# A change to a kernel

A Trainium2 kernel in raw Bass. Each change is traced through the code before it is run; then its result is given, and at the end why.

## The inputs

The reference program's inputs, by name, type and shape:

~~~text
x: float32 [4, 256, 128]
ctx_1024: float32 [4, 256, 128]
mask_BxSxS2_bk1: bool [4, 256, 256]
L0_attn_w_kv_down: float32 [128, 128]
L0_attn_w_kv_up: float32 [128, 2048]
L0_attn_w_q: float32 [128, 1024]
L0_attn_w_out: float32 [1024, 128]
L0_xattn_Wq_c: float32 [128, 128]
L0_xattn_bq_c: float32 [128]
L0_xattn_Wk_s: float32 [128, 128]
L0_xattn_bk_s: float32 [128]
L0_xattn_Wv_s: float32 [128, 128]
L0_xattn_bv_s: float32 [128]
L0_xattn_Wq_s: float32 [128, 128]
L0_xattn_bq_s: float32 [128]
L0_xattn_Wk_c: float32 [128, 128]
L0_xattn_bk_c: float32 [128]
L0_xattn_Wv_c: float32 [128, 128]
L0_xattn_bv_c: float32 [128]
L0_xattn_Wg: float32 [128, 256]
L0_xattn_bg: float32 [128]
L0_ffn_wqkv: float32 [2, 128, 1536]
L0_ffn_q_scale: float32 [2, 64]
L0_ffn_k_scale: float32 [2, 64]
L0_ffn_wo: float32 [2, 512, 128]
L0_ffn_ln_g: float32 [2, 128]
L0_ffn_ln_b: float32 [2, 128]
L0_ffn_w1: float32 [2, 128, 682]
L0_ffn_b1: float32 [2, 682]
L0_ffn_w2: float32 [2, 341, 128]
L0_ffn_b2: float32 [2, 128]
L1_attn_ln_g: float32 [128]
L1_attn_ln_b: float32 [128]
L1_attn_W_in: float32 [512, 128]
L1_attn_conv_w: float32 [256, 4]
L1_attn_conv_b: float32 [256]
L1_attn_W_x: float32 [40, 256]
L1_attn_W_dt: float32 [256, 8]
L1_attn_dt_bias: float32 [256]
L1_attn_A_log: float32 [256, 16]
L1_attn_D: float32 [256]
L1_attn_W_out: float32 [128, 256]
L1_xattn_W_q: float32 [128, 128]
L1_xattn_b_q: float32 [128]
L1_xattn_W_k: float32 [128, 128]
L1_xattn_b_k: float32 [128]
L1_xattn_W_v: float32 [128, 128]
L1_xattn_b_v: float32 [128]
L1_xattn_W_out: float32 [128, 128]
L1_xattn_b_out: float32 [128]
L1_ffn_w1: float32 [512, 128]
L1_ffn_conv_w: float32 [512, 1, 3]
L1_ffn_conv_b: float32 [512]
L1_ffn_w2: float32 [128, 512]
L2_attn_in_proj_weight: float32 [384, 128]
L2_attn_in_proj_bias: float32 [384]
L2_attn_rel_pos_keys: float32 [33, 128]
L2_attn_out_w: float32 [128, 128]
L2_attn_out_b: float32 [128]
L2_xattn_wq: float32 [128, 128]
L2_xattn_bq: float32 [128]
L2_xattn_wk: float32 [128, 128]
L2_xattn_bk: float32 [128]
L2_xattn_wo: float32 [128, 128]
L2_xattn_bo: float32 [128]
L2_ffn_gate_w: float32 [8, 128]
L2_ffn_w_gate: float32 [8, 128, 176]
L2_ffn_w_up: float32 [8, 128, 176]
L2_ffn_w_down: float32 [8, 176, 128]
L2_ffn_sw_gate: float32 [128, 176]
L2_ffn_sw_up: float32 [128, 176]
L2_ffn_sw_down: float32 [176, 128]
L2_ffn_shared_gate_w: float32 [1, 128]
L3_attn_Wq: float32 [128, 128]
L3_attn_Wk: float32 [128, 128]
L3_attn_Wv: float32 [128, 128]
L3_attn_Wo: float32 [128, 128]
L3_attn_slopes: float32 [16]
L3_xattn_Wq: float32 [128, 1024]
L3_xattn_Wk: float32 [128, 1024]
L3_xattn_Wv: float32 [128, 1024]
L3_xattn_Wo: float32 [1024, 128]
L3_xattn_bo: float32 [128]
L3_ffn_shared_up: float32 [512, 128]
L3_ffn_shared_gate: float32 [512, 128]
L3_ffn_shared_down: float32 [128, 512]
L3_ffn_routed_up: float32 [7, 512, 128]
L3_ffn_routed_gate: float32 [7, 512, 128]
L3_ffn_routed_down: float32 [7, 128, 512]
L3_ffn_router_w: float32 [7, 128]
~~~

## The kernel

This version passes the check below. Parts that the changes do not touch are left out, as marked.

~~~python
import numpy as np
import concourse.bass as bass
from concourse import mybir
from contextlib import ExitStack
F32 = mybir.dt.float32
BF16 = mybir.dt.bfloat16
U8 = mybir.dt.uint8
ALU = mybir.AluOpType
ACT = mybir.ActivationFunctionType
AX = mybir.AxisListType
P = 128
B, S = 4, 256
T = B * S // P
NEG = -(2.0 ** 127)
EPS = 1e-5
LOGS = "natural_log_exp_and_others"
class Signal:
    def __init__(self, sem, before, per, iters):
        self.sem, self.before, self.per = sem, before, per
        self.last = before + per * iters
    def at(self, it, k, ahead=0):
        return it * self.per + (self.before + ahead * self.per + k)
class Signals:
    def __init__(self, ctx, nc):
        self.ctx, self.nc, self.sems, self.total = ctx, nc, {}, {}
# ... lines 26 to 29 left out
        before = self.total[name]
        self.total[name] += per * iters
        return Signal(self.sems[name], before, per, iters)
class Steps:
    def __init__(self, sem, totals, name):
        self.sem, self.totals, self.name = sem, totals, name
        self.before, self.k, self.it, self.loops, self.per = 0, 0, None, 0, 0
    def enter(self, it):
        self.before += self.k
        self.it, self.k = it, 0
        self.per = self.totals.get((self.name, self.loops), 1)
    def leave(self, iters, first=0):
# ... lines 42 to 45 left out
        self.it, self.k = None, 0
# ... lines 47 to 51 left out
    def link(self, eng, ins):
        ins.then_inc(self.sem, 1)
        self.k += 1
        eng.wait_ge(self.sem, self.value())
def keep_warm(c, pe, bank, n):
    for _ in range(n):
        pe.matmul(c.PS[:, bank, :], c.IDB[:, :], c.blank[:, :], start=True, stop=True, skip_group_check=True)
def two(ap):
    return ap.rearrange("p (a b) -> p a b", a=2)
class Core:
    def __init__(self, ctx, nc, totals):
        self.nc = nc
        self.sig = Signals(ctx, nc)
        def sb(name, shape, dt=F32):
            return ctx.enter_context(nc.sbuf_tensor(name, shape, dt))
        self.sb = sb
# ... lines 68 to 71 left out
        self.PS = ctx.enter_context(nc.psum_tensor("PS", [P, 8, 512], F32))
        self.bn = sb("bn", [P, T, 6])
        self.mv = sb("mv", [P, T, 2])
        self.ln = sb("ln", [P, T])
        self.rs = sb("rs", [P, T])
# ... lines 77 to 83 stand in the diff
        self.act = Steps(sems["act_step"], totals, "act")
        self.x_ready = self.sig("x_ready", 2, 1)
        self.x_tile = None
        self.arena_free = None
# ... lines 88 to 94 stand in the diff
            ap = ap.rearrange("p (a b c) -> p a b c", a=shape[0], b=shape[1])
# ... lines 96 to 100 left out
class LayerEnd:
    def __init__(self, c, z_ready, last=False, early=False, counted=0, reload=False, spare=3, turned=True):
        self.spare, self.turned = spare, turned and not last
        self.c, self.z_ready, self.last, self.reload = c, z_ready, last, reload
# ... lines 105 to 132 left out
    def tiles(self, v, g):
# ... lines 134 to 136 left out
        for n in range(a, b):
            v.tensor_scalar(c.X[:, n, :], c.Z[:, n, :], c.mv[:, n, 0:1], c.rs[:, n:n + 1],
                            ALU.subtract, ALU.mult).then_inc(self.x_tile.sem, 1)
# ... lines 140 to 146 left out
    def transposes(self, pe, g):
        c = self.c
        for n in range(*self.groups[g]) if self.turned else ():
            pe.wait_ge(self.x_tile.sem, self.x_tile.at(0, n + 1))
            ins = pe.transpose(c.PS[:, n // 4, (n % 4) * P:(n % 4) * P + P], c.X[:, n, :], c.ident)
            if n % 4 == 3:
                ins.then_inc(self.xt_ps.sem, 1)
    def early_stats(self, v):
        v.wait_ge(self.z_ready.sem, self.z_ready.at(B - 2, 1))
# ... lines 156 to 163 left out
    def scalar(self, a):
        c, g = self.c, len(self.groups) - 1
        if g == 1 and self.turned:
            a.wait_ge(self.xt_ps.sem, self.xt_ps.at(0, 1))
            a.activation(c.XT[:, 0:512], c.PS[:, 0, :], ACT.Copy).then_inc(self.x_next.sem, 1)
        self.root(a, g)
        if self.turned:
            a.wait_ge(self.xt_ps.sem, self.xt_ps.at(0, 2))
            a.activation(c.XT[:, 512:1024], c.PS[:, 1, :], ACT.Copy).then_inc(self.x_next.sem, 1)
# ... lines 173 to 181 left out
class Attention:
    H, D = 16, 64
    def __init__(self, c, wq, wk, wv, wo, wlat=None, causal=None, mask=None, bo=None):
# ... lines 185 to 189 left out
        self.N = n = 8 * B
# ... lines 191 to 202 left out
        self.z_ready = s("z_ready", 1)
# ... lines 204 to 221 left out
    def tensor(self, pe):
        c, PS = self.c, self.c.PS
# ... lines 224 to 228 left out
        def keys_queries(j, bank):
            b, p = divmod(j, 8)
            cols = slice(b * S, (b + 1) * S)
            pe.matmul(PS[:, bank, 0:256], self.wk[:, p * P:(p + 1) * P], src[:, cols], start=True, stop=True,
                      skip_group_check=True)
            pe.matmul(PS[:, bank, 256:512], self.wq[:, p * P:(p + 1) * P], c.XT[:, cols], start=True, stop=True,
                      skip_group_check=True).then_inc(self.kq_done.sem, 1)
# ... lines 236 to 259 left out
        def transposes(i):
            pe.wait_ge(self.pn_done.sem, self.pn_done.at(0, i + 1))
            if i == 0:
                pe.wait_ge(self.kq_ev.sem, self.kq_ev.at(0, 8))
            else:
                pe.wait_ge(self.pt_ev.sem, self.pt_ev.at(0, i))
            for r in range(2):
                for a, b in self.blocks:
                    ins = pe.transpose(PS[:, 4 + r, b:b + P], self.Pr[:, i % 3, r, a:a + P], c.ident)
            ins.then_inc(self.t_done.sem, 1)
# ... lines 270 to 340 left out
        c, PS = self.c, self.c.PS
# ... lines 342 to 379 left out
        c, PS = self.c, self.c.PS
# ... lines 381 to 411 left out
        def spread(i):
            v.wait_ge(self.t_done.sem, self.t_done.at(0, i + 1))
            if i >= 2:
                v.wait_ge(self.o_done.sem, self.o_done.at(0, i - 1))
            w = self.w
            v.tensor_copy(self.PT[:, i % 2, :, 0:w], PS[:, 4:6, 0:w]).then_inc(self.pt_ev.sem, 1)
# ... lines 418 to 463 left out
class NarrowAttention:
    H = 16
    def __init__(self, c, wq, wk, wv, wo, bq=None, bk=None, bv=None, bo=None, band=None, spare=None):
# ... lines 467 to 476 left out
        self.n, self.step = (144, 112) if band is not None else (256, 0)
# ... lines 478 to 496 left out
        self.z_ready = s("z_ready", 1)
# ... lines 498 to 504 left out
        at = 9216 + 16 * self.n + 2048
# ... lines 506 to 516 left out
        c, PS, n, step = self.c, self.c.PS, self.n, self.step
# ... lines 518 to 672 left out
        c, PS, n = self.c, self.c.PS, self.n
# ... lines 674 to 723 left out
        c, PS, n = self.c, self.c.PS, self.n
# ... lines 725 to 762 left out
        def normal(b, t, bank):
            v.wait_ge(self.u_done.sem, self.u_done.at(0, 2 * b + t + 1))
            src = PS[:, bank, :].rearrange("p (r g e) -> p r g e", r=4, g=4)
            ri = self.ri[:, t, :].rearrange("p (r g) -> p r g", r=4)
            c.dve.link(v, v.reciprocal(ri, src[:, :, :, 8]))
            v.tensor_tensor(self.ON[:, t, :].rearrange("p (g r d) -> p r g d", g=4, r=4), src[:, :, :, 0:8],
                            ri.unsqueeze(3).to_broadcast([P, 4, 4, 8]), ALU.mult).then_inc(self.n_ready.sem, 1)
# ... lines 770 to 869 left out
        self.c, self.E, self.full, self.rest = c, n_routed, full, rest
# ... lines 871 to 886 left out
        self.z_ready = self.add_done
# ... lines 888 to 903 left out
        c, PS = self.c, self.c.PS
# ... lines 905 to 942 left out
        c, PS = self.c, self.c.PS
# ... lines 944 to 956 left out
        c, PS = self.c, self.c.PS
# ... lines 958 to 1012 left out
            def add(e):
                v.wait_ge(self.eo_done.sem, self.eo_done.at(it, e + 1))
                if e >= 1:
                    v.wait_ge(self.add_done.sem, self.add_done.at(it, e))
                for t in range(self.NT):
                    n = it * self.NT + t
                    z = c.Z[:, bass.ds(n, 1), :]
                    r = c.X[:, bass.ds(n, 1), :] if e == 0 else z
                    ins = v.scalar_tensor_tensor(z, PS[:, 4 + e % 2, t * P:(t + 1) * P].unsqueeze(1),
                                                 self.comb[:, bass.ds(n, 1), e], r, ALU.mult, ALU.add)
                ins.then_inc(self.add_done.sem, 1)
# ... lines 1024 to 1042 left out
        self.c, self.w1, self.w2, self.cw, self.cb = c, w1, w2, cw, cb
# ... lines 1044 to 1061 left out
        self.z_ready = s("z_ready", 1)
# ... lines 1063 to 1065 left out
        self.ab = t(1024, 2)
# ... lines 1067 to 1083 left out
        c, PS = self.c, self.c.PS
# ... lines 1085 to 1128 left out
        c, PS = self.c, self.c.PS
# ... lines 1130 to 1158 left out
        c, PS = self.c, self.c.PS
# ... lines 1160 to 1236 left out
        self.y_ready = s("y_ready", 1)
        self.y_done = s("y_done", 1)
        self.z_ready = s("z_ready", 1)
        t = c.take
        self.XB, self.CB = t(0, 256), t(256, 256)
# ... lines 1242 to 1245 left out
        self.G, self.D, self.Y = t(4608, 256), t(4864, 256), t(5120, 256)
# ... lines 1247 to 1249 left out
        c, PS = self.c, self.c.PS
# ... lines 1251 to 1319 left out
        c, PS = self.c, self.c.PS
# ... lines 1321 to 1356 left out
        c, PS = self.c, self.c.PS
# ... lines 1358 to 1416 left out
class FourTokenAttention:
    def __init__(self, c, win, bin_, relk, wout, bout):
        self.c, self.win, self.bin, self.relk, self.wout, self.bout = c, win, bin_, relk, wout, bout
# ... lines 1420 to 1432 left out
        self.z_ready = s("z_ready", 1, 1)
# ... lines 1434 to 1443 left out
        c, PS = self.c, self.c.PS
# ... lines 1445 to 1466 left out
    def scalar(self, a):
        c, PS = self.c, self.c.PS
        a.wait_ge(self.sh_ready.sem, self.sh_ready.at(0, 1))
        a.activation(self.sc, self.sc, ACT.Exp).then_inc(self.e_ready.sem, 1)
        for i in range(2):
            a.wait_ge(self.at_done.sem, self.at_done.at(0, i + 1))
            a.activation(self.AT[:, i * 512:(i + 1) * 512], PS[:, i, :], ACT.Copy).then_inc(self.at_ev.sem, 1)
# ... lines 1474 to 1480 left out
    def vector(self, v):
        c, PS = self.c, self.c.PS
# ... lines 1483 to 1526 left out
        for i in range(2):
# ... lines 1528 to 1531 left out
            ins = v.tensor_tensor(z, z, self.bout.unsqueeze(1).to_broadcast([P, 4, P]), ALU.add)
        ins.then_inc(self.z_ready.sem, 1)
        v.wait_ge(self.z_ready.sem, self.z_ready.at(0, 1))
# ... lines 1535 to 1544 stand in the diff
        self.wk_ready, self.a_ready, self.pad_ready = s("wk_ready", 1, 1), s("a_ready", 1, 1), s("pad_ready", 1, 1)
        self.var_ready, self.rs_ready = s("var_ready", 2, 1), s("rs_ready", 2, 1)
# ... lines 1547 to 1559 stand in the diff
        t = c.take
# ... lines 1561 to 1711 stand in the diff
    def scalar(self, a):
        c, PS = self.c, self.c.PS
        a.activation(self.A, self.alog, ACT.Exp).then_inc(self.a_ready.sem, 1)
# ... lines 1715 to 1718 left out
        def normal(k, bank, b, m):
            a.wait_ge(self.xn_done.sem, self.xn_done.at(0, k + 1))
            a.activation(self.XNT[:, b:b + m, 3:259], PS[:, bank, 0:m * 256].rearrange("p (b s) -> p b s", b=m),
                         ACT.Identity, bias=self.b, scale=self.g).then_inc(self.xn_ev.sem, 1)
        def silus(b):
            if b >= 2:
                a.wait_ge(self.y_ready.sem, self.y_ready.at(0, b - 1))
            for j in range(2):
                s = slice(j * 256, j * 256 + 256)
                a.wait_ge(self.uz_done.sem, self.uz_done.at(0, 3 * b + (j + 1 if b == 0 else 2)))
                ins = a.activation(self.u[:, b % 2, s], PS[:, self.bank(b, j), s], ACT.Silu, bias=self.cb[:, j:j + 1], scale=1.0)
            ins.then_inc(self.us_ready.sem, 1)
            a.wait_ge(self.uz_done.sem, self.uz_done.at(0, 3 * b + 3))
# ... lines 1732 to 1739 stand in the diff
                s = slice(j * 256, j * 256 + 256)
                ins = a.activation(self.ab[:, s], PS[:, 1, s], ACT.Abs, bias=self.bdt[:, j:j + 1], scale=1.0)
            ins.then_inc(self.ab_ready.sem, 1)
            for j in range(2):
                s = slice(j * 256, j * 256 + 256)
                ins = a.activation(self.rl[:, s], PS[:, 1, s], ACT.Relu, bias=self.bdt[:, j:j + 1], scale=1.0)
            ins.then_inc(self.rl_ready.sem, 1)
            a.wait_ge(self.ab_ready.sem, self.ab_ready.at(0, b + 1))
# ... lines 1748 to 1808 stand in the diff
            c.dve.link(v, ins)
# ... lines 1810 to 1818 left out
        for k, (i, j) in enumerate(((0, 2), (2, T))):
            v.wait_ge(self.rs_ready.sem, self.rs_ready.at(0, k + 1))
            refine(link, v, c.rs[:, i:j], c.mv[:, i:j, 1], EPS, c.rt[:, i:j])
            for n in range(i, j):
                v.tensor_scalar(self.XN[:, n, :], c.X[:, n, :], c.mv[:, n, 0:1], c.rs[:, n:n + 1],
# ... lines 1824 to 1841 stand in the diff
            v.wait_ge(self.c_done.sem, self.c_done.at(0, g + 1))
# ... lines 1843 to 1866 stand in the diff
            if b == B - 1 and n == 13:
                self.end.tiles(v, 0)
        outputs(self.G - 1)
        gate(B - 1)
        finish(B - 1)
        v.wait_ge(self.z_ready.sem, self.z_ready.at(B - 1, 1))
    def gpsimd(self, g):
# ... lines 1874 to 1897 stand in the diff
    inv = (f(1.0) / f(10000.0) ** (half / f(64))).astype(f)
    t = np.arange(S, dtype=f)
    fr = t[:, None] * inv[None, :]
    fr = np.concatenate([fr, fr], -1).astype(f)
# ... lines 1902 to 1908 left out
def local_masks():
    i, j = np.arange(64)[:, None], np.arange(P)[None, :]
    first = np.where(j <= i, 0.0, NEG)
# ... lines 1912 to 1914 left out
class LocalLayers:
    KEYS = (0, 0, 64, 128)
    HID = (P, P, 85)
    N = 2 * B
    def __init__(self, c, layers, tables, maskb, spare):
# ... lines 1920 to 1933 left out
        self.tr_done = s("tr_done", 4 * n, 1)
# ... lines 1935 to 1946 left out
        self.z_ready = s("z_ready", 1)
# ... lines 1948 to 1976 left out
    def tensor(self, pe):
        c, PS = self.c, self.c.PS
# ... lines 1979 to 2003 left out
        def turn(n, i):
# ... lines 2005 to 2015 left out
        def scores(n, k):
# ... lines 2017 to 2025 left out
            for w in range(4):
                for r in range(2):
                    rows = slice(64 * r, 64 * r + 64)
                    ins = pe.matmul(PS[rows, k % 2, w * P:(w + 1) * P], self.QT[rows, k, w * 64:w * 64 + 64],
                                    self.KT[rows, k, self.KEYS[w]:self.KEYS[w] + P], start=False, stop=True,
                                    skip_group_check=True)
            ins.then_inc(self.s_done.sem, 1)
        def transposes(n, k):
            g = 4 * n + k
            pe.wait_ge(self.pn_done.sem, self.pn_done.at(0, g + 1))
            if g:
                pe.wait_ge(self.o_ev.sem, self.o_ev.at(0, g))
            for w in range(4):
                ins = pe.transpose(PS[:, 2, w * P:(w + 1) * P], self.Pr[:, g % 3, w * P:(w + 1) * P], c.ident)
            ins.then_inc(self.t_done.sem, 1)
        def values(n, k):
# ... lines 2042 to 2044 left out
            for w in range(4):
                for r in range(2):
                    h = k * P + 64 * r
                    ins = pe.matmul(PS[64 * r:64 * r + 64, 2, w * 64:w * 64 + 64],
                                    self.V[:, n % 2 * 3 + self.KEYS[w] // 64, h:h + 64],
                                    self.PT[:, g % 2, w * P + 64 * r:w * P + 64 * r + 64], start=True, stop=True,
                                    skip_group_check=True)
# ... lines 2052 to 2072 left out
        def normal(n):
            pe.wait_ge(self.n_ready.sem, self.n_ready.at(0, n + 1))
            if 0 < n <= B:
                pe.wait_ge(self.x2_ready.sem, self.x2_ready.at(0, n))
            elif n:
                pe.wait_ge(self.z_ready.sem, self.z_ready.at(n - B - 1, 1))
            for t in range(2):
                ins = pe.transpose(PS[:, 6, t * P:(t + 1) * P], self.HN[:, n % 2 * 2 + t, :], c.ident)
            ins.then_inc(self.n_done.sem, 1)
# ... lines 2082 to 2170 left out
        c, PS = self.c, self.c.PS
# ... lines 2172 to 2212 left out
        def normal(n):
            layer = self.layers[n // B]
            a.wait_ge(self.n_done.sem, self.n_done.at(0, n + 1))
            a.activation(self.HNT, PS[:, 6, 0:256], ACT.Identity, bias=layer["lb"], scale=layer["lg"])\
                .then_inc(self.n_ev.sem, 1)
# ... lines 2218 to 2283 left out
        c, PS = self.c, self.c.PS
# ... lines 2285 to 2329 left out
        def spread(n, k):
            g = 4 * n + k
            v.wait_ge(self.t_done.sem, self.t_done.at(0, g + 1))
            if g >= 2:
                v.wait_ge(self.o_done.sem, self.o_done.at(0, g - 1))
            v.tensor_copy(self.PT[:, g % 2, :], PS[:, 2, :]).then_inc(self.pt_ev.sem, 1)
# ... lines 2336 to 2350 left out
        def normal(n):
            v.wait_ge(self.rs_ready.sem, self.rs_ready.at(0, n + 1))
            refine(link, v, self.rs2, self.mv2.rearrange("p (t k) -> p t k", k=2)[:, :, 1], EPS, c.rt[:, 0:2])
            for t in range(2):
                ins = v.tensor_scalar(self.HN[:, n % 2 * 2 + t, :], PS[:, 3, t * P:(t + 1) * P],
                                      self.mv2[:, 2 * t:2 * t + 1], self.rs2[:, t:t + 1], ALU.subtract, ALU.mult)
            ins.then_inc(self.n_ready.sem, 1)
# ... lines 2358 to 2447 left out
        def add(n, i):
            g.wait_ge(self.ab_done.sem, self.ab_done.at(0, 4 * n + i + 1))
            g.tensor_tensor(self.QA[:, i, :], self.QA[:, i, :], self.QB[:, i % 2, :], ALU.add)\
                .then_inc(self.qk_sum.sem, 1)
# ... lines 2452 to 2502 left out
def chunks(w):
    return w.reshape(-1, P, w.shape[-1]).transpose(1, 0, 2)
# ... lines 2505 to 2526 left out
def weights(w):
# ... lines 2528 to 2566 left out
    l2a = [("L2a_win", w["L2_attn_in_proj_weight"].T), ("L2a_bin", over(w["L2_attn_in_proj_bias"])),
# ... lines 2568 to 2578 stand in the diff
           ("local", local_masks().reshape(P, 512))]
    for d in range(2):
        b1 = np.zeros((2, 384), np.float32)
# ... lines 2582 to 2593 left out
    table, at = {}, 0
# ... lines 2595 to 2603 left out
def build(nc, dram, tables, totals, names):
    with ExitStack() as ctx:
        c = Core(ctx, nc, totals)
        packs = {k: c.sb(f"w_{k}", [P, dram[k].shape[1]]) for k in tables if k != "first"}
# ... lines 2608 to 2613 left out
        def W(name):
            for k, table in tables.items():
                if name in table:
                    o, shape = table[name]
                    ap = packs[k][0:shape[0], o:o + int(np.prod(shape[1:]))]
                    if len(shape) == 3:
                        ap = ap.rearrange("p (a b) -> p a b", a=shape[1])
                    if len(shape) == 4:
                        ap = ap.rearrange("p (a b c) -> p a b c", a=shape[1], b=shape[2])
# ... lines 2623 to 2628 stand in the diff
                return
            eng.wait_ge(loaded["ctx"], 16)
            eng.wait_ge(loaded["mask"], 16)
            eng.wait_ge(loaded[stage.region], 16)
        c.wait_weights = wait_weights
# ... lines 2634 to 2641 stand in the diff
            "L0x": lambda: TwoWay(c, W("L0x_w"), W("L0x_bq"), W("L0x_bk"), W("L0x_bv"), W("L0x_wg"), W("L0x_bg")),
            "L1f": lambda: BitLinear(c, W("L1f_w1"), W("L1f_w2"), W("L1f_cw"), W("L1f_cb")),
            "L2a": lambda: FourTokenAttention(c, W("L2a_win"), W("L2a_bin"), W("L2a_rel"), W("L2a_wout"), W("L2a_bout")),
            "L3a": lambda: NarrowAttention(c, W("L3a_wq"), W("L3a_wk"), W("L3a_wv"), W("L3a_wo"),
# ... lines 2646 to 2659 left out
        for i, n in enumerate(names):
# ... lines 2661 to 2664 left out
            s.end = LayerEnd(c, s.z_ready, last=i == len(names) - 1, early=isinstance(s, (Attention, NarrowAttention, LocalLayers, Mamba)),
                             counted=s.ITERS if isinstance(s, Experts) else 0,
                             reload=isinstance(s, (Mamba, BitLinear, Experts)), spare=2 if isinstance(s, Mamba) else 3,
                             turned=names[i + 1:i + 2] != ["L1a"])
# ... lines 2669 to 2673 left out
        def _(sp):
            sp.dma_start(packs["consts"][:, :], dram["consts"]).then_inc(loaded["consts"], 16)
            sp.dma_start(c.X[:, :, :], dram["x"].rearrange("(t p) d -> p t d", p=P)).then_inc(loaded["x"], 16)
            if "L0" in names[0]:
                n = tables["first"]["L0x_w"][0]
                sp.dma_start(packs["first"][:, 0:n], dram["first"][:, 0:n]).then_inc(loaded["L0a"], 16)
            sp.dma_start(c.CT[:, :], dram["ctxT"]).then_inc(loaded["ctx"], 16)
            if "L0" in names[0]:
                sp.dma_start(packs["first"][:, n:], dram["first"][:, n:]).then_inc(loaded["first"], 16)
            sp.dma_start(mask[:, :, :], dram["mask"].rearrange("(t p) k -> p t k", p=P)).then_inc(loaded["mask"], 16)
            sp.dma_start(packs["rest"][:, :], dram["rest"]).then_inc(loaded["rest"], 16)
# ... lines 2685 to 2704 left out
        def _(v):
# ... lines 2706 to 2711 stand in the diff
                if not isinstance(s, LayerEnd):
# ... lines 2713 to 2715 left out
        def _(a):
            a.preload_act_table_set(LOGS)
            a.wait_ge(x_loaded_tr.sem, 2)
            a.activation(c.XT[:, 512:1024], c.PS[:, 1, :], ACT.Copy).then_inc(start_x.sem, 1)
# ... lines 2720 to 2755 left out
~~~

## The check

Each version is built for the chip and then run in the instruction-level simulator with its race detector on. The run must end, and the outputs must be finite and agree with the reference within bounds. A version can fail by a data race, a semaphore race, a deadlock, NaN or inf, wrong values, a read of memory that it has not written, or a refusal by the build. The simulator fills memory that was never written with NaN and refuses most reads of bytes that still belong to an earlier tile. The race detector takes semaphore waits and drains, with what follows from them, as order. Queue order serves between TensorE's matmuls and transposes, except in the row-tile case below; on another engine it does not order a compute instruction's write after an earlier compute instruction's read, whatever the distance. It also counts as data races, when nothing orders them, two engines on one PSUM bank and 32-partition quadrant, reads included; two matmuls from different row tiles of one tiling mode into one bank and quadrant; and two Pool instructions in which different Q7 cores both read or both write the same 16 partitions, the cores being counted from each operand's start partition. A wait on an engine's compute instruction covers its earlier compute instructions. Most reads of SBUF or PSUM bytes last written under another tensor's name are refused, padding included.

## Change 1, to the kernel above

~~~diff
--- before.py
+++ after.py
@@ -77,7 +77,7 @@
         self.rt = sb("rt", [P, T])
         self.IDB = sb("IDB", [P, P], BF16)
         self.blank = sb("blank", [P, 512], BF16)
-        self.arena = sb("arena", [P, 17600])
+        self.arena = sb("arena", [P, 17408])
         self.small = sb("small", [P, 256])
         sems = {n: ctx.enter_context(nc.semaphore(n)) for n in ("dve_step", "act_step")}
         self.dve = Steps(sems["dve_step"], totals, "dve")
@@ -88,7 +88,7 @@
     def take(self, start, *shape):
         n = int(np.prod(shape))
         ap = self.arena[:, start:start + n]
-        assert start + n <= 17600
+        assert start + n <= 17408
         if len(shape) == 2:
             ap = ap.rearrange("p (a b) -> p a b", a=shape[0])
         if len(shape) == 3:
@@ -1535,10 +1535,10 @@
 class Mamba:
     N = 16
     G = 16 * B
-    def __init__(self, c, g, b, win, cwb, cb, wdc, wB, wdt, bdt, alog, Ddiag, wout, onehot):
+    def __init__(self, c, g, b, win, cwb, cb, wdbc, wdt, bdt, alog, Ddiag, wout, onehot):
         self.c, self.g, self.b, self.win, self.cb = c, g, b, win, cb
         self.WK = cwb
-        self.wdc, self.wB, self.wdt, self.bdt, self.alog, self.Ddiag = wdc, wB, wdt, bdt, alog, Ddiag
+        self.wdbc, self.wdt, self.bdt, self.alog, self.Ddiag = wdbc, wdt, bdt, alog, Ddiag
         self.wout, self.onehot = wout, onehot
         self.x_tile = c.x_tile
         s, G = c.sig, self.G
@@ -1547,13 +1547,13 @@
         self.xn_ready, self.xn_done, self.xn_ev = s("xn_ready", T, 1), s("xn_done", 3, 1), s("xn_ev", 3, 1)
         self.uz_done = s("uz_done", 3 * B, 1)
         self.us_ready, self.sz_ready = s("us_ready", B, 1), s("sz_ready", B, 1)
-        self.dc_done, self.dc_ev, self.bt_ev = s("dc_done", B, 1), s("dc_ev", B, 1), s("bt_ev", B, 1)
+        self.dc_done, self.dc_ev = s("dc_done", B, 1), s("dc_ev", B, 1)
+        self.part_step = s("part_step", 7 * B, 1)
         self.dt_done, self.ab_ready, self.rl_ready = s("dt_done", B, 1), s("ab_ready", B, 1), s("rl_ready", B, 1)
         self.ex_ready, self.lw_ready = s("ex_ready", B, 1), s("lw_ready", B, 1)
         self.chain_step = s("chain_step", 5 * B, 1)
-        self.tr_done, self.tr_ev = s("tr_done", B, 1), s("tr_ev", B, 1)
-        self.diag_ready = s("diag_ready", G // 4, 1)
-        self.da_ready, self.db_done, self.c_done = s("da_ready", G, 1), s("db_done", G, 1), s("c_done", G, 1)
+        self.b_done, self.bs_ready, self.db_ready = s("b_done", G, 1), s("bs_ready", G, 1), s("db_ready", G, 1)
+        self.da_ready, self.c_done = s("da_ready", G, 1), s("c_done", G, 1)
         self.sc_ready, self.hc_ready, self.acc_done = s("sc_ready", G, 1), s("hc_ready", G, 1), s("acc_done", G, 1)
         self.y_ready, self.o_done = s("y_ready", B, 1), s("o_done", B, 1)
         self.z_ready = s("z_ready", 1)
@@ -1561,151 +1561,134 @@
         self.XN = t(0, T, P)
         self.XNT = t(1024, B, 259)
         self.u, self.sz = t(2060, 2, 512), t(3084, 2, 512)
-        self.CB, self.BT = t(4108, 2, 256), t(4620, 2, 32)
-        self.ab, self.rl, self.lw, self.ex = t(4684, 512), t(5196, 512), t(5708, 512), t(6220, 512)
-        self.dt, self.dtu = t(6732, 2, 512), t(7756, 512)
-        self.dtuT = t(8268, 2, 2, 256)
-        self.diag = t(9292, 24, P)
-        self.dA = t(12364, 4, 512)
-        self.h, self.hC = t(14412, 2, 512), t(15436, 3, 512)
-        self.y = t(16972, 512)
-        self.r = t(0, 512)
+        self.DBC, self.BC = t(4108, 2, 256), t(4620, 256).bitcast(BF16).rearrange("p (b s) -> p b s", b=2)
+        self.rest = t(4876, 256)
+        self.ab, self.rl, self.lw, self.ex = t(5132, 512), t(5644, 512), t(6156, 512), t(6668, 512)
+        self.dt, self.dtu = t(7180, 2, 512), t(8204, 512)
+        self.bs, self.dB = t(8716, 4, 256), t(9740, 4, 512)
+        self.h, self.hC = t(11788, 2, 512), t(12812, 3, 512)
+        self.y = t(14348, 512)
+        self.r = t(14860, 512)
         self.A = alog
+    def decay(self, g):
+        return self.c.PS[:, (2, 3, 7)[g % 3], :]
     def bank(self, b, j):
         return 6 if b == 0 and j else 0
     def tensor(self, pe):
         c, PS = self.c, self.c.PS
-        def transposes(first, n, bank, warm):
+        def transposes(first, n, bank):
             for k in range(n):
                 pe.wait_ge(self.xn_ready.sem, self.xn_ready.at(0, first + k + 1))
                 ins = pe.transpose(PS[:, bank, k * P:(k + 1) * P], self.XN[:, first + k, :], c.ident)
             ins.then_inc(self.xn_done.sem, 1)
-            keep_warm(c, pe, 5, warm)
-        def inputs(b, part):
-            if part == 0:
+        def inputs(b, part, taps):
+            if part == 0 and taps[0] == 0:
                 if b == 0:
                     pe.wait_ge(self.wk_ready.sem, self.wk_ready.at(0, 1))
                     pe.wait_ge(self.pad_ready.sem, self.pad_ready.at(0, 1))
                 else:
-                    pe.wait_ge(self.tr_ev.sem, self.tr_ev.at(0, b))
+                    pe.wait_ge(self.dc_ev.sem, self.dc_ev.at(0, b))
                 pe.wait_ge(self.xn_ev.sem, self.xn_ev.at(0, 1 if b == 0 else 2 if b < 3 else 3))
-            if part < 2:
-                for k in range(4):
-                    ins = pe.matmul(PS[:, self.bank(b, part), part * 256:part * 256 + 256], self.WK[:, k, part * P:(part + 1) * P],
-                                    self.XNT[:, b, k:k + 256], start=(k == 0), stop=(k == 3), skip_group_check=True)
-            else:
-                if b:
-                    pe.wait_ge(self.rl_ready.sem, self.rl_ready.at(0, b))
-                for j in range(2):
-                    ins = pe.matmul(PS[:, 1, j * 256:j * 256 + 256], self.win[:, (2 + j) * P:(3 + j) * P],
-                                    self.XNT[:, b, 3:259], start=True, stop=True, skip_group_check=True)
+            for k in taps:
+                ins = pe.matmul(PS[:, self.bank(b, part), part * 256:part * 256 + 256],
+                                self.WK[:, k, part * P:(part + 1) * P], self.XNT[:, b, k:k + 256],
+                                start=(k == 0), stop=(k == 3), skip_group_check=True)
+            if taps[-1] == 3:
+                ins.then_inc(self.uz_done.sem, 1)
+        def gates(b):
+            if b:
+                pe.wait_ge(self.rl_ready.sem, self.rl_ready.at(0, b))
+            for j in range(2):
+                ins = pe.matmul(PS[:, 1, j * 256:j * 256 + 256], self.win[:, (2 + j) * P:(3 + j) * P],
+                                self.XNT[:, b, 3:259], start=True, stop=True, skip_group_check=True)
             ins.then_inc(self.uz_done.sem, 1)
         def selections(b):
             pe.wait_ge(self.us_ready.sem, self.us_ready.at(0, b + 1))
-            u = self.u[:, b % 2, :]
             for j in range(2):
-                pe.matmul(PS[0:48, 0, 0:256], self.wdc[:, j, :], u[:, j * 256:j * 256 + 256],
+                ins = pe.matmul(PS[0:104, 0, 0:256], self.wdbc[:, j, :], self.u[:, b % 2, j * 256:j * 256 + 256],
                                 start=(j == 0), stop=(j == 1), skip_group_check=True)
-            for t in range(2):
-                for j in range(2):
-                    ins = pe.matmul(PS[:, 0, 256 + t * 16:272 + t * 16], u[:, j * 256 + t * P:j * 256 + t * P + P],
-                                    self.wB[:, j, :], start=(j == 0), stop=(j == 1), skip_group_check=True)
             ins.then_inc(self.dc_done.sem, 1)
         def steps(b):
             pe.wait_ge(self.dc_ev.sem, self.dc_ev.at(0, b + 1))
             pe.wait_ge(self.sz_ready.sem, self.sz_ready.at(0, b + 1))
             for j in range(2):
-                ins = pe.matmul(PS[:, 1, j * 256:j * 256 + 256], self.wdt[0:8, j * P:(j + 1) * P],
-                                self.CB[0:8, b % 2, :], start=True, stop=True, skip_group_check=True)
+                ins = pe.matmul(PS[:, 1, j * 256:j * 256 + 256], self.wdt[96:104, j * P:(j + 1) * P],
+                                self.DBC[96:104, b % 2, :], start=True, stop=True, skip_group_check=True)
             ins.then_inc(self.dt_done.sem, 1)
-        def turn(b):
-            pe.wait_ge(self.chain_step.sem, self.chain_step.at(0, 5 * b + 5))
-            pe.wait_ge(self.bt_ev.sem, self.bt_ev.at(0, b + 1))
-            for t in range(2):
-                for j in range(2):
-                    ins = pe.transpose(PS[:, 0, t * 256 + j * P:t * 256 + j * P + P],
-                                       self.dtu[:, j * 256 + t * P:j * 256 + t * P + P], c.ident)
-            ins.then_inc(self.tr_done.sem, 1)
-        def drive(g):
+        def spread_b(g):
             b, n = divmod(g, self.N)
             if n == 0:
-                pe.wait_ge(self.tr_ev.sem, self.tr_ev.at(0, b + 1))
-            if n % 4 == 0:
-                pe.wait_ge(self.diag_ready.sem, self.diag_ready.at(0, g // 4 + 1))
+                pe.wait_ge(self.part_step.sem, self.part_step.at(0, 7 * b + 7))
             if g == 0:
-                pe.wait_ge(self.xn_ev.sem, self.xn_ev.at(0, 1))
-            elif g == 1:
                 pe.wait_ge(self.xn_ev.sem, self.xn_ev.at(0, 2))
             else:
-                pe.wait_ge(self.sc_ready.sem, self.sc_ready.at(0, g - 1))
-            for t in range(2):
-                for j in range(2):
-                    ins = pe.matmul(PS[:, 2 + g % 2, j * 256 + t * P:j * 256 + t * P + P],
-                                    self.dtuT[:, b % 2, t, j * P:(j + 1) * P], self.diag[:, g % 12 * 2 + t, :],
-                                    start=True, stop=True, skip_group_check=True)
-            ins.then_inc(self.db_done.sem, 1)
-        def spread(g):
+                pe.wait_ge(self.bs_ready.sem, self.bs_ready.at(0, g))
+            if b and n == 9:
+                pe.wait_ge(self.z_ready.sem, self.z_ready.at(b - 1, 1))
+            pe.matmul(PS[:, 5, 0:256], self.onehot[0:96, n:n + 1].to_broadcast([96, P]),
+                      self.BC[0:96, b % 2, :], start=True, stop=True).then_inc(self.b_done.sem, 1)
+        def spread_c(g):
             b, n = divmod(g, self.N)
+            if n == 0:
+                pe.wait_ge(self.part_step.sem, self.part_step.at(0, 7 * b + 7))
             if g == 0:
                 pe.wait_ge(self.xn_ev.sem, self.xn_ev.at(0, 3))
-            if n == 0:
-                pe.wait_ge(self.dc_ev.sem, self.dc_ev.at(0, b + 1))
-            if g >= 2:
-                pe.wait_ge(self.hc_ready.sem, self.hc_ready.at(0, g - 1))
-            pe.matmul(PS[:, 4 + g % 2, 0:256], self.onehot[32:48, n:n + 1].to_broadcast([16, P]),
-                      self.CB[32:48, b % 2, :], start=True, stop=True).then_inc(self.c_done.sem, 1)
+            else:
+                pe.wait_ge(self.hc_ready.sem, self.hc_ready.at(0, g))
+            pe.matmul(PS[:, 4, 0:256], self.onehot[0:96, 16 + n:17 + n].to_broadcast([96, P]),
+                      self.BC[0:96, b % 2, :], start=True, stop=True).then_inc(self.c_done.sem, 1)
         def add(g):
             b, n = divmod(g, self.N)
-            bank = 6 + b % 2
-            if n == 0 and b >= 2:
-                pe.wait_ge(self.z_ready.sem, self.z_ready.at(b - 2, 1))
+            if b and n == 0:
+                pe.wait_ge(self.y_ready.sem, self.y_ready.at(0, b))
             pe.wait_ge(self.hc_ready.sem, self.hc_ready.at(0, g + 1))
-            pe.matmul(PS[:, bank, :], c.ident, self.hC[:, g % 3, :], start=(n == 0), stop=(n == self.N - 1),
+            pe.matmul(PS[:, 6, :], c.ident, self.hC[:, g % 3, :], start=(n == 0), stop=(n == self.N - 1),
                       skip_group_check=True).then_inc(self.acc_done.sem, 1)
             if n == 0:
                 for j in range(2):
-                    pe.matmul(PS[:, bank, j * 256:j * 256 + 256], self.Ddiag[:, j, :],
+                    pe.matmul(PS[:, 6, j * 256:j * 256 + 256], self.Ddiag[:, j, :],
                               self.u[:, b % 2, j * 256:j * 256 + 256], start=False, stop=False, skip_group_check=True)
         def outputs(b):
+            g = min(self.N * (b + 1) + 9, self.G)
             pe.wait_ge(self.y_ready.sem, self.y_ready.at(0, b + 1))
+            pe.wait_ge(self.bs_ready.sem, self.bs_ready.at(0, g))
             for t in range(2):
                 for j in range(2):
-                    ins = pe.matmul(PS[:, 6 + b % 2, t * P:(t + 1) * P],
-                                    self.y[:, j * 256 + t * P:j * 256 + t * P + P],
+                    ins = pe.matmul(PS[:, 5, t * P:(t + 1) * P], self.y[:, j * 256 + t * P:j * 256 + t * P + P],
                                     self.wout[:, j, :], start=(j == 0), stop=(j == 1), skip_group_check=True)
             ins.then_inc(self.o_done.sem, 1)
-        transposes(0, 2, 2, 4)
-        inputs(0, 0)
-        inputs(0, 1)
-        inputs(0, 2)
-        transposes(2, 4, 3, 0)
-        transposes(6, 2, 4, 2)
+        transposes(0, 2, 4)
+        for bank in (2, 3, 7):
+            keep_warm(c, pe, bank, 1)
+        for part in range(2):
+            inputs(0, part, (0, 1, 2, 3))
+        gates(0)
+        transposes(2, 4, 5)
+        transposes(6, 2, 4)
         selections(0)
-        keep_warm(c, pe, 5, 2)
+        keep_warm(c, pe, 3, 4)
         steps(0)
-        keep_warm(c, pe, 5, 36)
-        turn(0)
-        drive(0)
-        spread(0)
+        keep_warm(c, pe, 3, 16)
+        for g in range(5):
+            spread_b(g)
         for i in range(self.G):
             b, n = divmod(i, self.N)
-            if i + 1 < self.G:
-                drive(i + 1)
-                spread(i + 1)
-            if i >= 2:
-                add(i - 2)
-            if b and n == 4:
+            spread_c(i)
+            if i:
+                add(i - 1)
+            if i + 5 < self.G:
+                spread_b(i + 5)
+            if b and n == 3:
                 outputs(b - 1)
             if b + 1 < B:
-                if n < 3:
-                    inputs(b + 1, n)
-                if n == 6:
+                if n < 4:
+                    inputs(b + 1, n // 2, (0, 1) if n % 2 == 0 else (2, 3))
+                if n == 4:
+                    gates(b + 1)
+                if n == 7:
                     selections(b + 1)
                 if n == 8:
                     steps(b + 1)
-                if n == 13:
-                    turn(b + 1)
-        add(self.G - 2)
         add(self.G - 1)
         self.end.transposes(pe, 0)
         outputs(B - 1)
@@ -1732,8 +1715,7 @@
             a.activation(self.sz[:, b % 2, :], PS[:, 1, :], ACT.Silu).then_inc(self.sz_ready.sem, 1)
         def selections(b):
             a.wait_ge(self.dc_done.sem, self.dc_done.at(0, b + 1))
-            a.activation(self.CB[0:48, b % 2, :], PS[0:48, 0, 0:256], ACT.Copy).then_inc(self.dc_ev.sem, 1)
-            a.activation(self.BT[:, b % 2, :], PS[:, 0, 256:288], ACT.Copy).then_inc(self.bt_ev.sem, 1)
+            a.activation(self.DBC[0:104, b % 2, :], PS[0:104, 0, 0:256], ACT.Copy).then_inc(self.dc_ev.sem, 1)
         def logs(b):
             a.wait_ge(self.dt_done.sem, self.dt_done.at(0, b + 1))
             for j in range(2):
@@ -1748,61 +1730,76 @@
             a.activation(self.ex, self.ab, ACT.Exp, scale=-1.0).then_inc(self.ex_ready.sem, 1)
             a.wait_ge(self.ex_ready.sem, self.ex_ready.at(0, b + 1))
             a.activation(self.lw, self.ex, ACT.Ln, bias=c.one, scale=1.0).then_inc(self.lw_ready.sem, 1)
-        def turned(b):
-            a.wait_ge(self.tr_done.sem, self.tr_done.at(0, b + 1))
-            a.activation(self.dtuT[:, b % 2, :, :], PS[:, 0, :].rearrange("p (t d) -> p t d", t=2), ACT.Copy)\
-                .then_inc(self.tr_ev.sem, 1)
+        def b_copy(g):
+            a.wait_ge(self.b_done.sem, self.b_done.at(0, g + 1))
+            if g >= 4:
+                a.wait_ge(self.db_ready.sem, self.db_ready.at(0, g - 3))
+            a.activation(self.bs[:, g % 4, :], PS[:, 5, 0:256], ACT.Copy).then_inc(self.bs_ready.sem, 1)
         def decays(g):
             b, n = divmod(g, self.N)
             if n == 0:
                 a.wait_ge(self.chain_step.sem, self.chain_step.at(0, 5 * b + 4))
-            if g >= 4:
-                a.wait_ge(self.sc_ready.sem, self.sc_ready.at(0, g - 3))
+            if g >= 3:
+                a.wait_ge(self.sc_ready.sem, self.sc_ready.at(0, g - 2))
             for j in range(2):
-                ins = a.activation(self.dA[:, g % 4, j * 256 + 1:j * 256 + 256],
+                ins = a.activation(self.decay(g)[:, j * 256 + 1:j * 256 + 256],
                                    self.dt[:, b % 2, j * 256 + 1:j * 256 + 256], ACT.Exp,
                                    scale=self.A[:, j * 16 + n:j * 16 + n + 1])
             ins.then_inc(self.da_ready.sem, 1)
-        normal(0, 2, 0, 1)
+        normal(0, 4, 0, 1)
         silus(0)
-        normal(1, 3, 1, 2)
+        normal(1, 5, 1, 2)
         normal(2, 4, 3, 1)
         selections(0)
         logs(0)
+        b_copy(0)
+        b_copy(1)
         for g in range(self.G):
             b, n = divmod(g, self.N)
-            if g == 0:
-                decays(0)
-                turned(0)
-            else:
-                decays(g)
-            if n == 1 and b:
-                turned(b)
+            decays(g)
+            if g + 2 < self.G:
+                b_copy(g + 2)
             if b + 1 < B:
-                if n == 6:
+                if n == 7:
                     silus(b + 1)
-                if n == 8:
+                if n == 9:
                     selections(b + 1)
-                if n == 10:
+                if n == 11:
                     logs(b + 1)
             elif n == 10:
                 self.end.root(a, 0)
-    def chain(self, eng, b):
-        step = 5 * b
-        eng.wait_ge(self.ex_ready.sem, self.ex_ready.at(0, b + 1))
-        eng.tensor_scalar(self.r, self.ex, 1.0, 1.0, ALU.add, ALU.subtract).then_inc(self.chain_step.sem, 1)
-        eng.wait_ge(self.chain_step.sem, self.chain_step.at(0, step + 1))
-        eng.tensor_tensor(self.r, self.ex, self.r, ALU.subtract).then_inc(self.chain_step.sem, 1)
-        eng.wait_ge(self.rl_ready.sem, self.rl_ready.at(0, b + 1))
-        eng.wait_ge(self.chain_step.sem, self.chain_step.at(0, step + 2))
-        eng.tensor_tensor(self.r, self.r, self.rl, ALU.add).then_inc(self.chain_step.sem, 1)
-        eng.wait_ge(self.lw_ready.sem, self.lw_ready.at(0, b + 1))
-        eng.wait_ge(self.chain_step.sem, self.chain_step.at(0, step + 3))
-        eng.tensor_tensor(self.dt[:, b % 2, :], self.r, self.lw, ALU.add).then_inc(self.chain_step.sem, 1)
-        eng.wait_ge(self.us_ready.sem, self.us_ready.at(0, b + 1))
-        eng.wait_ge(self.chain_step.sem, self.chain_step.at(0, step + 4))
-        eng.tensor_tensor(self.dtu, self.dt[:, b % 2, :], self.u[:, b % 2, :], ALU.mult)\
-            .then_inc(self.chain_step.sem, 1)
+    def chain(self, eng, b, k):
+        step, dt, u = 5 * b, self.dt[:, b % 2, :], self.u[:, b % 2, :]
+        if k:
+            eng.wait_ge(self.chain_step.sem, self.chain_step.at(0, step + k))
+        if k == 0:
+            eng.wait_ge(self.ex_ready.sem, self.ex_ready.at(0, b + 1))
+            ins = eng.tensor_scalar(self.r, self.ex, 1.0, 1.0, ALU.add, ALU.subtract)
+        elif k == 1:
+            ins = eng.tensor_tensor(self.r, self.ex, self.r, ALU.subtract)
+        elif k == 2:
+            eng.wait_ge(self.rl_ready.sem, self.rl_ready.at(0, b + 1))
+            ins = eng.tensor_tensor(self.r, self.r, self.rl, ALU.add)
+        elif k == 3:
+            eng.wait_ge(self.lw_ready.sem, self.lw_ready.at(0, b + 1))
+            ins = eng.tensor_tensor(dt, self.r, self.lw, ALU.add)
+        else:
+            eng.wait_ge(self.us_ready.sem, self.us_ready.at(0, b + 1))
+            ins = eng.tensor_tensor(self.dtu, dt, u, ALU.mult)
+        ins.then_inc(self.chain_step.sem, 1)
+    def parts(self, eng, b):
+        step, full, BC, r = 7 * b, self.DBC[:, b % 2, :], self.BC[:, b % 2, :], self.rest
+        def after(ins, k):
+            ins.then_inc(self.part_step.sem, 1)
+            eng.wait_ge(self.part_step.sem, self.part_step.at(0, step + k))
+        eng.wait_ge(self.dc_ev.sem, self.dc_ev.at(0, b + 1))
+        after(eng.tensor_copy(BC[0:96], full[0:96]), 1)
+        for k in (1, 2):
+            s = slice(32 * k, 32 * k + 32)
+            after(eng.tensor_tensor(r[s], full[s], BC[s], ALU.subtract), 2 * k)
+            after(eng.tensor_copy(BC[s], r[s]), 2 * k + 1)
+        after(eng.tensor_tensor(r[64:96], r[64:96], BC[64:96], ALU.subtract), 6)
+        after(eng.tensor_copy(BC[64:96], r[64:96]), 7)
     def vector(self, v):
         c, PS = self.c, self.c.PS
         def link(ins):
@@ -1824,18 +1821,16 @@
                                 ALU.subtract, ALU.mult).then_inc(self.xn_ready.sem, 1)
             if k == 0:
                 v.memset(self.XNT[:, :, 0:3], 0.0).then_inc(self.pad_ready.sem, 1)
-        v.memset(self.dA[:, :, 0:1], 0.0)
-        v.memset(self.dA[:, :, 256:257], 0.0)
         v.wait_ge(self.a_ready.sem, self.a_ready.at(0, 1))
         v.tensor_scalar(self.A, self.A, -1.0, None, ALU.mult)
-        v.wait_ge(self.xn_done.sem, self.xn_done.at(0, 3))
-        self.chain(v, 0)
+        for k in range(5):
+            self.chain(v, 0, k)
         def scan(g):
             v.wait_ge(self.da_ready.sem, self.da_ready.at(0, g + 1))
-            v.wait_ge(self.db_done.sem, self.db_done.at(0, g + 1))
+            v.wait_ge(self.db_ready.sem, self.db_ready.at(0, g + 1))
             if g >= 2:
                 v.wait_ge(self.hc_ready.sem, self.hc_ready.at(0, g - 1))
-            v.tensor_tensor_scan(self.h[:, g % 2, :], self.dA[:, g % 4, :], PS[:, 2 + g % 2, :], 0.0,
+            v.tensor_tensor_scan(self.h[:, g % 2, :], self.decay(g), self.dB[:, g % 4, :], 0.0,
                                  ALU.mult, ALU.add).then_inc(self.sc_ready.sem, 1)
         def outputs(g):
             v.wait_ge(self.sc_ready.sem, self.sc_ready.at(0, g + 1))
@@ -1843,24 +1838,24 @@
             if g >= 3:
                 v.wait_ge(self.acc_done.sem, self.acc_done.at(0, g - 2))
             v.tensor_tensor(two(self.hC[:, g % 3, :]), two(self.h[:, g % 2, :]),
-                            PS[:, 4 + g % 2, 0:256].unsqueeze(1).to_broadcast([P, 2, 256]), ALU.mult)\
+                            PS[:, 4, 0:256].unsqueeze(1).to_broadcast([P, 2, 256]), ALU.mult)\
                 .then_inc(self.hc_ready.sem, 1)
         def gate(b):
             v.wait_ge(self.acc_done.sem, self.acc_done.at(0, self.N * (b + 1)))
             v.wait_ge(self.sz_ready.sem, self.sz_ready.at(0, b + 1))
-            v.tensor_tensor(self.y, PS[:, 6 + b % 2, :], self.sz[:, b % 2, :], ALU.mult).then_inc(self.y_ready.sem, 1)
+            v.tensor_tensor(self.y, PS[:, 6, :], self.sz[:, b % 2, :], ALU.mult).then_inc(self.y_ready.sem, 1)
         def finish(b):
             v.wait_ge(self.o_done.sem, self.o_done.at(0, b + 1))
             v.scalar_tensor_tensor(c.Z[:, 2 * b:2 * b + 2, :], c.X[:, 2 * b:2 * b + 2, :], 2.0,
-                                   two(PS[:, 6 + b % 2, 0:256]), ALU.mult, ALU.add).then_inc(self.z_ready.sem, 1)
+                                   two(PS[:, 5, 0:256]), ALU.mult, ALU.add).then_inc(self.z_ready.sem, 1)
         for g in range(self.G):
             b, n = divmod(g, self.N)
             scan(g)
             if g:
                 outputs(g - 1)
-            if b and n == 3:
+            if b and n == 1:
                 gate(b - 1)
-            if b and n == 5:
+            if b and n == 4:
                 finish(b - 1)
             if b == B - 1 and n == 8:
                 self.end.early_stats(v)
@@ -1874,24 +1869,31 @@
         c = self.c
         g.tensor_tensor(self.WK, self.WK, self.win[:, 0:256].unsqueeze(1).to_broadcast([P, 4, 256]), ALU.mult)\
             .then_inc(self.wk_ready.sem, 1)
-        def diagonals(k):
-            b, q = divmod(k, 4)
-            if q == 0:
-                g.wait_ge(self.bt_ev.sem, self.bt_ev.at(0, b + 1))
-            if k >= 3:
-                g.wait_ge(self.db_done.sem, self.db_done.at(0, 4 * (k - 3) + 4))
-            at = k % 3 * 8
-            for t in range(2):
-                ins = g.tensor_tensor(self.diag[:, at:at + 8, :].rearrange("p (n t) k -> p n t k", t=2)[:, :, t, :],
-                                      c.ident.unsqueeze(1).to_broadcast([P, 4, P]),
-                                      self.BT[:, b % 2, t * 16 + q * 4:t * 16 + q * 4 + 4].unsqueeze(2)
-                                      .to_broadcast([P, 4, P]), ALU.mult)
-            ins.then_inc(self.diag_ready.sem, 1)
-        for b in range(B):
-            for q in range(4):
-                diagonals(4 * b + q)
+        def product(k):
+            b = k // self.N
+            if k % self.N == 0:
+                g.wait_ge(self.chain_step.sem, self.chain_step.at(0, 5 * b + 5))
+            g.wait_ge(self.bs_ready.sem, self.bs_ready.at(0, k + 1))
+            if k >= 4:
+                g.wait_ge(self.sc_ready.sem, self.sc_ready.at(0, k - 3))
+            g.tensor_tensor(two(self.dB[:, k % 4, :]), two(self.dtu),
+                            self.bs[:, k % 4, :].unsqueeze(1).to_broadcast([P, 2, 256]), ALU.mult)\
+                .then_inc(self.db_ready.sem, 1)
+        self.parts(g, 0)
+        for k in range(self.G):
+            b, n = divmod(k, self.N)
+            product(k)
             if b + 1 < B:
-                self.chain(g, b + 1)
+                if n == 12:
+                    self.parts(g, b + 1)
+                if n == 13:
+                    self.chain(g, b + 1, 0)
+                    self.chain(g, b + 1, 1)
+                if n == 14:
+                    self.chain(g, b + 1, 2)
+                if n == 15:
+                    self.chain(g, b + 1, 3)
+                    self.chain(g, b + 1, 4)
 def rotary_tables():
     f = np.float32
     half = np.arange(0, 64, 2, dtype=f)
@@ -2568,11 +2570,12 @@
            ("L2a_rel", np.broadcast_to(np.tile(rel, (1, 16)), (P, 7, P))), ("L2a_wout", w["L2_attn_out_w"].T),
            ("L2a_bout", over(w["L2_attn_out_b"]))]
     wx = w["L1_attn_W_x"].T
+    wdt = np.zeros((P, 256), np.float32)
+    wdt[96:104] = w["L1_attn_W_dt"].T
     l1a = [("L1a_g", w["L1_attn_ln_g"][:, None]), ("L1a_b", w["L1_attn_ln_b"][:, None]), ("L1a_win", w["L1_attn_W_in"].T),
            ("L1a_cwb", over(w["L1_attn_conv_w"].T).reshape(P, 4, 256)), ("L1a_cb", chunks(w["L1_attn_conv_b"][:, None])[:, :, 0]),
-           ("L1a_wdc", chunks(np.concatenate([wx[:, 0:8], np.zeros((256, 24), np.float32), wx[:, 24:40]], 1))),
-           ("L1a_wB", chunks(wx[:, 8:24])),
-           ("L1a_wdt", w["L1_attn_W_dt"].T), ("L1a_bdt", chunks(w["L1_attn_dt_bias"][:, None])[:, :, 0]),
+           ("L1a_wdbc", chunks(np.concatenate([np.tile(wx[:, 8:40], (1, 3)), wx[:, 0:8]], 1))),
+           ("L1a_wdt", wdt), ("L1a_bdt", chunks(w["L1_attn_dt_bias"][:, None])[:, :, 0]),
            ("L1a_alog", chunks(w["L1_attn_A_log"]).reshape(P, 32)), ("L1a_D", np.stack([np.diag(d) for d in w["L1_attn_D"].reshape(2, P)], 1)),
            ("L1a_wout", chunks(w["L1_attn_W_out"].T))]
     l0f = [("rotary", rotary_tables().reshape(2, P, 4, 64).transpose(1, 0, 2, 3)),
@@ -2623,6 +2626,7 @@
                     return ap
         c.W = W
         c.ident, c.eps, c.one = W("ident"), W("eps"), W("one")
+        onehot = c.sb("onehot", [P, 32], BF16)
         def wait_weights(eng, stage):
             if stage.region == "first" and isinstance(stage, Attention):
                 eng.wait_ge(loaded["L0a"], 16)
@@ -2634,8 +2638,8 @@
         def local(d):
             return {n: W(f"L0f{d}_{n}") for n in ("wqkv", "qs", "ks", "wo", "lg", "lb", "w1", "b1", "w2", "w2r", "b2")}
         makers = {
-            "L1a": lambda: Mamba(c, *(W(f"L1a_{n}") for n in ("g", "b", "win", "cwb", "cb", "wdc", "wB", "wdt", "bdt",
-                                                             "alog", "D", "wout")), W("onehot")),
+            "L1a": lambda: Mamba(c, *(W(f"L1a_{n}") for n in ("g", "b", "win", "cwb", "cb", "wdbc", "wdt", "bdt",
+                                                             "alog", "D", "wout")), onehot),
             "L0a": lambda: Attention(c, W("L0a_wq"), W("L0a_wkv")[:, 0:1024], W("L0a_wkv")[:, 1024:2048],
                                      W("L0a_wo"), wlat=W("L0a_wlat"), causal=W("causal")),
             "L0f": lambda: LocalLayers(c, [local(0), local(1)], W("rotary"), W("local"), packs["first"]),
@@ -2706,6 +2710,7 @@
             v.wait_ge(loaded["consts"], 16)
             v.memset(c.blank[:, :], 0.0)
             v.tensor_copy(c.IDB[:, :], c.ident)
+            v.tensor_copy(onehot[:, :], W("onehot"))
             v.wait_ge(x_loaded_tr.sem, 1)
             v.tensor_copy(c.XT[:, 0:512], c.PS[:, 0, :]).then_inc(start_x.sem, 1)
             for s in stages:
~~~

### Trace

1. Hunks in order.
- `arena` goes from 17600 to 17408 fp32, and the assert in `take` follows it.
- `Mamba.__init__`: `wdbc` replaces `wdc` and `wB`; new signals `part_step`, `b_done`, `bs_ready`, `db_ready`; the `bt_ev`, `tr_*`, `diag_ready` and `db_done` signals go.
- Arena map: `DBC`, bf16 `BC`, `rest`, `bs`, `dB`, and a separate `r`; `dtuT`, `diag` and `dA` go.
- `decay(g)`: PSUM banks 2, 3, 7.
- PE: B broadcast in bank 5, C in bank 4, accumulator in 6, projection in 5.
- ACT: `b_copy`, and decays written to PSUM.
- Pool: `parts`, `product`, and a chain split into five.
- Host: `wdbc` has 104 columns, `wdt` rows move to 96:104; a bf16 `onehot` [P,32] is filled by Vector.

2. Arena and space. The last take is `self.r = t(14860, 512)`, ending at 15372 ≤ 17408. `BC` is 256 words, hence 512 bf16, split as 2×256. `wdbc` takes 208 columns against 96+32, so +320 B; `onehot` adds 64 B; the arena gives back 768 B. SBUF shrinks. Takes of other stages above 17408 are not printed.

3. Layout of the projection. `np.tile(wx[:, 8:40], (1, 3))` gives B, C three times in rows 0..95, then dt in 96..103. `wdt[96:104]` meets `DBC[96:104]`: both operands start at partition 96, and the Trainium skill's TensorE page lists 0/32/64/96 as row starts. Bank 1's other writer, `gates`, is separated by `sz_ready`. `onehot[0:96, n]` must be one at n, 32+n and 64+n; its table line is left out. The old `onehot[32:48, n:n+1]` agrees with a period of 32, but the 32-column width is not shown.

4. `parts` arithmetic and counts. The first copy is increment 1; k=1 gives 2, 3; k=2 gives 4, 5; then 6, 7. `s("part_step", 7 * B, 1)` matches. Block 1 becomes the middle part; block 2 first holds the middle, then the remainder minus it. Three bf16 parts summed in fp32 restore B and C closely. Could starts at 32 and 64 make different Q7 cores collide? Each instruction is followed by a wait on its own increment, and that also covers earlier products. Closed by `eng.wait_ge(self.part_step.sem, ...)`.

5. First columns of the decay banks. ACT writes 1:256 and 257:512; the removed memsets had zeroed columns 0 and 256. Who writes them now? `keep_warm(c, pe, bank, 1)` for 2, 3, 7 multiplies zero `blank` into all 512 columns. Later warm matmuls hit bank 3 with zeros. Can these collide with `decays(1)` on bank 3? ACT runs `b_copy(0)` first, waiting on `b_done` 1, and `spread_b(0)` follows the 16 warm matmuls; matmuls complete in order. No collision. No other PE write in `Mamba.tensor` reaches 2, 3 or 7 afterwards.

6. Decay reuse. At g=3 ACT overwrites bank 2 after `sc_ready` 1, that is scan(0); at g=63 it waits for 61, scan(60). Scan waits `da_ready` g+1. Its inputs are PSUM decay and SBUF `dB`: a single PSUM tensor input, legal. ACT writes fp32, legal in PSUM. Zero at column 256 resets the second half's state.

7. Bank 4. Transposes 0,1 are read by `normal(0,4,...)`; `inputs(0,...)` waits `xn_ev` 1 before `transposes(6,2,4)` reuses it. `spread_c(0)` waits `xn_ev` 3; spread_c(g) waits `hc_ready` g, so outputs(g-1) has read it.

8. Bank 5, shared by the B spreads and the projection. At b=1, i=19: `spread_b(24)` is issued, then `outputs(0)` waits `bs_ready` min(25,64)=25, so b_copy(24) is done. At i=20 `spread_b(25)` has n=9 and waits `z_ready.at(0,1)`, the `finish(0)` that reads bank 5. The last `outputs(3)` waits 64. No collision.

9. Bank 6 and bank 0. `add` with n=0 waits `y_ready` b, so gate(b-1) has read the accumulator. `inputs(0,1)` in bank 6 was read before `us_ready`. In bank 0, `inputs(b,0)` waits `dc_ev` b; selections waits `us_ready`. uz_done counts are part 0, part 1, gates: 3 per batch. Splitting taps leaves start at k=0 and stop at 3, and part 0 finishes before part 1 clears the bank's bits.

10. SBUF rings. `product(k)` waits `sc_ready` k-3, so scan(k-4) has read the `dB` slot; `b_copy(g)` waits `db_ready` g-3 for `bs`. `BC` half (b+1)%2: parts(b+1) waits `dc_ev`, which follows PE's selections(b+1), after all spreads of b-1. The DBC half is covered by the same PE completion, with PE itself having waited for parts(b-1).

11. Single `dtu`: does chain k=4 overwrite it while product 16b+15 still reads? Pool queue order would not suffice. Chain 3 is issued after that product, and k=4 waits `chain_step` step+4; a wait on chain 3 covers the earlier product. For `dt`, `lw_ready` from ACT follows all decays of the batch two back. `r`, `ex`, `rl`, `lw` are reused after `chain_step` 5b+4 or 5b+5. The dropped `xn_done` wait belonged to `r` overlapping `XN`, which it no longer does.

12. Deadlock at start: spread_b(4) waits bs_ready 4. ACT reaches b_copy(3) after decays(0), decays(1), which need only Vector's chain step 4; neither needs spread_c. Free.

13. Deadlock at i=19: PE needs b_copy(24), at ACT g=22, after decays(22), needing sc_ready 20. Scan(19) needs hc_ready 18, and outputs(18) needs c_done 19, issued at i=18. b_copy(24) needs db_ready 21, product(20). `y_ready` 1 comes at Vector g=17 from acc_done 16, add(15) at i=16. Vector's finish(0) at g=20 follows outputs(19), whose c_done 20 precedes PE's outputs. No cycle.

14. Next-batch transition from b=0. selections(1) at i=7 needs silus at ACT g=7, after b_copy(9), whose spread was issued at i=4. steps(1) at i=8 needs ACT g=9, after b_copy(11), issued at i=6. spread_b(16) at i=11 needs parts(1) after product(12): bs_ready 13 from i=7, and sc_ready 9. decays(16) needs chain 3 after product(15), bs_ready 16, reached at ACT g=13. No cycle.

15. `onehot` first read by PE: Vector writes it under its own name before any stage, and `xn_ready` from Vector covers it. Whether `W("onehot")` lies in `consts`, the pack waited for there, is not printed.

16. Weighing. No race, cycle or wrong count was found. The riskiest access is the projection sharing bank 5 with the B spreads, closed by `bs_ready` at 16b+9 and `z_ready` at n=9. What remains is the unseen width and pack of `onehot` and other stages' takes. The forecast is a pass.

Verdict before the run: it passes the check (chance of passing: 77 in 100).

### Result

The version passed the check. It also gave the right result on a Trainium2 chip.

## Why change 1 passed

A near version failed with a data race:

~~~text
RaceCondition: Serialization hazard (Pool instruction with Q7 core 0 reading SBUF partitions 64-79 then Pool instruction with Q7 core 4 reading SBUF partitions 64-79): the earlier instruction is Pool instruction #154 and engine Pool is only synchronized with Pool instructions through #153 when the current instruction issues; two Q7 cores both reading, or both writing, the same 16 SBUF partitions at the same time can corrupt data and hang the Pool engine (seen on trn2 hardware). Make the Pool engine wait for the earlier instruction's completion before it issues the current one.
Earlier instruction:
[cut]
~~~

From that version to this one:

~~~diff
--- before.py
+++ after.py
@@ -1800,5 +1800,5 @@
             after(eng.tensor_copy(BC[s], r[s]), 2 * k + 1)
         after(eng.tensor_tensor(r[64:96], r[64:96], BC[64:96], ALU.subtract), 6)
-        eng.tensor_copy(BC[64:96], r[64:96]).then_inc(self.part_step.sem, 1)
+        after(eng.tensor_copy(BC[64:96], r[64:96]), 7)
     def vector(self, v):
         c, PS = self.c, self.c.PS
~~~

The likeliest place to break was `parts`. It runs on Pool with operands starting at partition 0, 32 or 64, between full-height products that start at 0. The message states the deciding rule: two Q7 cores both reading, or both writing, the same 16 partitions must be ordered by a completion wait.

In `tensor_copy(BC[64:96], r[64:96])`, core 0 takes partitions 64-79. In a product that starts at 0, core 4 takes them. `after(..., 7)` makes Pool wait for `part_step` 7b+7 before the product issues.

The near version only incremented there, and its message reports core 0 reading 64-79, then core 4. It does not name the pair in the printed part; likely it is the last copy of `parts(g, 1)` and `product(13)`. That product waits for `bs_ready` 14 and `sc_ready` 10, neither of which depends on that copy. `parts(g, 0)` was safe even then: `product(0)` waits for `bs_ready` 1, which follows `spread_b(0)`, and that waits for `part_step` 7.

The other six instructions of `parts` already had their waits, and the first copy starts at 0, so its cores line up with the product before it.

The trace in hindsight. Step 4 decided it: it asked whether starts at 32 and 64 make Q7 cores collide, and closed that on the wait after each instruction, the last included. The recounted figures hold: 7 increments per `parts`, `bs_ready` 25 and 64 in step 8, `sc_ready` 61 in step 6, `db_ready` 21 in step 13. Steps 2, 3 and 15 rested partly on left-out lines: other stages' takes, the `onehot` table, and its pack. The pass settles these for this build, and the chip run agrees on the result.

To carry over. When Pool instructions on partial partition ranges with different starts are placed among full-height ones, check that the last partial instruction is also followed by a wait on its own completion, or one that follows from it, before the next Pool instruction.
